# A change to a kernel

A Trainium2 kernel in raw Bass. Each change is traced through the code before it is run; then its result is given, and at the end why.

## The inputs

The reference program's inputs, by name, type and shape:

~~~text
x: float32 [4, 512, 128]
ctx_1024: float32 [4, 32, 128]
mask_BxS2_bk0: bool [4, 32]
mask_BxSxS2_if1: int32 [4, 512, 32]
g_xattn: float32 [4]
g_ffn: float32 [4]
L0_xattn_Wq: float32 [128, 128]
L0_xattn_bq: float32 [128]
L0_xattn_Wk: float32 [128, 128]
L0_xattn_bk: float32 [128]
L0_xattn_Wv: float32 [128, 128]
L0_xattn_bv: float32 [128]
L0_xattn_Wo: float32 [128, 128]
L0_xattn_bo: float32 [128]
L0_ffn_weight: float32 [128, 128]
L0_ffn_bias: float32 [128]
L0_ffn_delta_w: float32 [128, 4]
L0_ffn_delta_act: float32 [1]
L1_xattn_Wq: float32 [128, 128]
L1_xattn_bq: float32 [128]
L1_xattn_Wk: float32 [128, 128]
L1_xattn_bk: float32 [128]
L1_xattn_Wv: float32 [128, 128]
L1_xattn_bv: float32 [128]
L1_xattn_Wo: float32 [128, 128]
L1_xattn_bo: float32 [128]
L1_ffn_Wr: float32 [128, 8]
L1_ffn_br: float32 [8]
L1_ffn_W1: float32 [8, 128, 512]
L1_ffn_b1: float32 [8, 512]
L1_ffn_g1: float32 [8, 512]
L1_ffn_be1: float32 [8, 512]
L1_ffn_W2: float32 [8, 512, 128]
L1_ffn_b2: float32 [8, 128]
L1_ffn_g2: float32 [8, 128]
L1_ffn_be2: float32 [8, 128]
L2_xattn_ln1_g: float32 [128]
L2_xattn_ln1_b: float32 [128]
L2_xattn_ln2_g: float32 [128]
L2_xattn_ln2_b: float32 [128]
L2_xattn_Wq: float32 [128, 1024]
L2_xattn_Wkv: float32 [128, 2048]
L2_xattn_Wo: float32 [1024, 128]
L2_ffn_w_ln1: float32 [128]
L2_ffn_Wq: float32 [128, 1024]
L2_ffn_Wkva: float32 [128, 48]
L2_ffn_Wkvb: float32 [16, 512]
L2_ffn_Wo: float32 [1024, 128]
L2_ffn_w_ln2: float32 [128]
L2_ffn_Wgate: float32 [128, 8]
L2_ffn_expert_bias: float32 [8]
L2_ffn_Wg: float32 [8, 128, 64]
L2_ffn_Wu: float32 [8, 128, 64]
L2_ffn_Wd: float32 [8, 64, 128]
L2_ffn_sWg: float32 [1, 128, 64]
L2_ffn_sWu: float32 [1, 128, 64]
L2_ffn_sWd: float32 [1, 64, 128]
L3_xattn_rms_scale: float32 [128]
L3_xattn_q_w: float32 [4, 128, 32]
L3_xattn_kv_w: float32 [2, 1, 128, 32]
L3_xattn_out_w: float32 [4, 32, 128]
L3_ffn_gate_w: float32 [64, 128]
L3_ffn_gate_bias: float32 [64]
L3_ffn_eg_w: float32 [64, 64, 128]
L3_ffn_eu_w: float32 [64, 64, 128]
L3_ffn_ed_w: float32 [64, 128, 64]
L3_ffn_sg_w: float32 [128, 128]
L3_ffn_su_w: float32 [128, 128]
L3_ffn_sd_w: float32 [128, 128]
~~~

## The kernel

This version passes the check below. Parts that the changes do not touch are left out, as marked.

~~~python
import concourse.bass as bass
from concourse import mybir
from collections import namedtuple
from contextlib import ExitStack
import numpy as np
FP32 = mybir.dt.float32
BF16 = mybir.dt.bfloat16
I32 = mybir.dt.int32
ALU = mybir.AluOpType
ACT = mybir.ActivationFunctionType
AX = mybir.AxisListType
P = 128
B, S, D = 4, 512, 128
T = S // P
K = 32
NK2 = S + K
# ... lines 17 to 20 left out
H2, HD2 = 16, 64
PAIRS = H2 * HD2 // P
LAT, ROPE, NOPE = 16, 32, 32
H3, HD3 = 4, 32
E3, I3, GRP = 64, 64, 8
CH3 = E3 * I3 // 512
SH3 = 128
# ... lines 28 to 35 left out
def record(**fields):
    return namedtuple("Record", fields)(**fields)
def flamingo_kernel(nc, a, at, early_at, out):
    with ExitStack() as ctx:
        sem_sets = ({}, {})
        def sems(parity, *names):
            for n in names:
                if n not in sem_sets[parity]:
                    sem_sets[parity][n] = ctx.enter_context(nc.semaphore(f"{n}_{'even' if parity == 0 else 'odd'}"))
            return record(**{n: sem_sets[parity][n] for n in names})
# ... lines 46 to 50 left out
        experts_3 = ctx.enter_context(nc.semaphore("experts_3_loaded"))
        def sb(name, shape, dt=FP32):
            return ctx.enter_context(nc.sbuf_tensor(name, shape, dt))
        psum = ctx.enter_context(nc.psum_tensor("psum", [P, 8 * 512], FP32))
        def bank(i, n=1):
            return psum[:, 512 * i:512 * (i + n)]
        def chained(eng, sem, start=0):
            count = [start]
            def link(instruction):
                count[0] += 1
                instruction.then_inc(sem, 1)
                eng.wait_ge(sem, count[0])
            return link
        def part(region, offset, shape):
            n = int(np.prod(shape[1:]))
            v = region[0:shape[0], offset:offset + n]
            if len(shape) == 3:
                v = v.rearrange("p (a b) -> p a b", a=shape[1])
# ... lines 69 to 78 stand in the diff
        def early(name, *shape):
            offset, rows = early_at[name]
            return part(region_b, offset, [rows, *shape])
        ident, causal, fold32 = resident("ident", P), resident("causal", P), resident("fold32", 32)
        cos2, sin2 = resident("cos2", S), resident("sin2", S)
# ... lines 84 to 95 left out
        lg1, lb1, lg2, lb2 = (resident(n, 1) for n in ("lg1", "lb1", "lg2", "lb2"))
        wq2, wkv2, wo2 = resident("wq2", H2 * HD2), resident("wkv2", 2 * H2 * HD2), resident("wo2", PAIRS, D)
        wl1, wl2 = resident("wl1", 1), resident("wl2", 1)
        mkva = resident("mkva", LAT + ROPE)
        mkvb = resident("mkvb", 4, 4, 2 * LAT)
        wgate2, bgate2 = resident("wgate2", E8), resident("bgate2", E8)
        wg2, wu2, wd2 = resident("wg2", E8, 64), resident("wu2", E8, 64), resident("wd2", 4, D)
# ... lines 103 to 109 stand in the diff
        mwo = resident("mwo", 4, D)
        w1 = part(region_a, 0, [P, E8, F1])
# ... lines 112 to 117 stand in the diff
        wq0s = sb("wq0s", [P, 1])
        bq1s = sb("bq1s", [P, 1])
# ... lines 120 to 160 left out
        rstd = sb("rstd", [P, T])
        rtmp = sb("rtmp", [P, T])
        rstd2 = sb("rstd2", [P, T])
        xn = sb("xn", [P, T, D])
        xnt = sb("xnt", [P, S])
# ... lines 166 to 187 stand in the diff
        m8b = sb("m8b", [P, T, 8])
        lg = sb("lg", [P, T, E3])
# ... lines 190 to 207 left out
        def over(ap, axis, shape):
            return ap.unsqueeze(axis).broadcast_to(shape)
# ... lines 210 to 228 left out
        def load_inputs(sp, b):
            for dst, src in ((ctx_tok[:, :], a["ctx_1024"][bass.ds(b, 1)].rearrange("o k d -> (o k) d")),
# ... lines 231 to 233 left out
                             (x_in[:, :, :], a["x"][bass.ds(b, 1)].rearrange("o (t p) d -> p (o t) d", p=P))):
                sp.dma_start(dst, src).then_inc(inputs, 16)
        def wait_inputs(sp):
            sp.wait_ge(inputs, 5 * 16)
        s = sems(0, "zeroed", "weights_in", "w2_in", "early_in", "be1_w2", "act", "dve", "pool", "pe", "rows", "wq_ready", "w2_scaled")
# ... lines 239 to 250 stand in the diff
                sp.wait_ge(s.rows, 1)
                sp.wait_ge(s.zeroed, 1)
                for j in range(3):
                    sp.dma_start(b1_rows[E8 * j:E8 * (j + 1), :], b1_parts[:, j, :]).then_inc(s.rows, 16)
                sp.wait_ge(s.w2_scaled, 1)
                sp.dma_start(w2_gained, w2).then_inc(s.w2_scaled, 16)
                sp.wait_ge(s.rows, 49)
# ... lines 258 to 303 left out
            def _(pool):
# ... lines 305 to 321 left out
                nc.gpsimd.tensor_copy(b1_parts[:, 2, :], resid).then_inc(s.rows, 1)
            @block.vector
            def _(dve):
                nc.vector.memset(mqa[:, :, :], 0.0).then_inc(s.dve, 1)
                nc.vector.memset(mqb[:, :, :], 0.0).then_inc(s.dve, 1)
# ... lines 327 to 334 stand in the diff
                dve.wait_ge(s.act, 4)
                link(fp4_quantise(link, fw0[:, :, :], 4, exp2_w[:, :], (big_r, big_r2), red[:, 0:4], red2[:, 0:4]))
# ... lines 337 to 345 left out
                half = HD3 // 2
# ... lines 347 to 364 left out
                nc.vector.tensor_tensor(bias2[:, :], psum[:, 4 * 512:6 * 512], b2, ALU.add)
        def load_experts_1(sp, sem):
            sp.dma_start(w1, a["w1"]).then_inc(sem, 16)
            sp.dma_start(w2, w2_gained).then_inc(sem, 16)
# ... lines 369 to 374 stand in the diff
                nc.vector.bn_stats(stats[:, t, :], src[:, t, :]).then_inc(s.stat, 1)
            for t in range(T):
                dve.wait_ge(s.stat, t + 1)
                nc.vector.bn_aggr(mv[:, t, :], stats[:, t, :]).then_inc(s.mv, 1)
        def norm_rstd(pool, s, second_eps=None):
            pool.wait_ge(s.mv, T)
            link = chained(pool, s.rstd)
            if second_eps is None:
                link(nc.gpsimd.tensor_scalar(rtmp[:, :], mv[:, :, 1], LN_EPS, None, ALU.add))
                nc.gpsimd.tensor_tensor(rstd[:, :], rtmp[:, :], neg_half[:, :], ALU.pow).then_inc(s.rstd, 1)
# ... lines 385 to 387 left out
            nc.gpsimd.tensor_tensor(rstd2[:, :], rtmp[:, :], neg_half[:, :], ALU.pow).then_inc(s.rstd, 1)
        def norm_apply(dve, s, steps, scale, dst, sem, src=x):
            dve.wait_ge(s.rstd, steps)
            for t in range(T):
                nc.vector.tensor_scalar(dst[:, t, :], src[:, t, :], mv[:, t, 0:1], scale[:, t:t + 1],
                                        ALU.subtract, ALU.mult).then_inc(sem, 1)
        def transpose_tokens(pe, s, src, dst, ready=False):
            for t in range(T):
                if not ready:
# ... lines 397 to 405 stand in the diff
                link(nc.vector.tensor_reduce(mx, sc, AX.X, ALU.max))
                nc.vector.tensor_tensor(sc, sc, over(mx, 2, [P, g, K]), ALU.subtract).then_inc(s.shifted, 1)
            if stage == 2:
                dve.wait_ge(s.exp, j + 1)
                link(nc.vector.tensor_reduce(mx, ex, AX.X, ALU.add))
                nc.vector.reciprocal(rs, mx).then_inc(s.rsum, 1)
            if stage in (None, 1):
                dve.wait_ge(s.exp, j + 1)
# ... lines 414 to 422 stand in the diff
            link(nc.vector.tensor_tensor(l8, logits, over(bias[:, :], 1, wide), ALU.add))
            for t in range(T):
                mm = nc.vector.max(m8[:, t, :], lg[:, t, 0:8])
            link(mm)
            nc.vector.tensor_tensor(e8, l8, m8[:, :, 0:1].broadcast_to(wide), ALU.subtract).then_inc(s.gshift, 1)
# ... lines 428 to 431 left out
            link(nc.vector.reciprocal(gsum[:, :], gsum[:, :]))
            nc.vector.tensor_tensor(c8, c8, over(gsum[:, :], 2, wide), ALU.mult).then_inc(s.comb, 1)
        c0 = sems(1, *NORM, "proj", "kv", "blk", "vo", "cstat", "cn", "ct", "cact", "cdve", "cpool", "kvx")
        a0 = sems(0, *NORM, "q", "qt", "sc", "shifted", "exp", "p", "pt", "pts", "y", "dve")
# ... lines 436 to 443 stand in the diff
        def context_block():
            s = c0
            with nc.Block() as block:
                @block.sync
                def _(sp):
                    clear_set(sp, 0)
                    sp.sem_clear(experts_3)
# ... lines 451 to 475 left out
                def _(act):
                    nc.scalar.activation(x[:, :, :], x_in[:, :, :], ACT.Copy)
                    for j, (dst, bias) in enumerate(((kt0, bk0), (vt0, bv0), (kt1, bk1), (vt1, bv1))):
                        act.wait_ge(s.proj, 4)
                        nc.scalar.activation(dst[:, :], bank(0)[:, K * j:K * j + K], ACT.Identity,
# ... lines 481 to 488 stand in the diff
                    nc.scalar.activation(vo1[:, :, :], bank(2).rearrange("p (c d) -> p c d", c=4), ACT.Copy)
                    act.wait_ge(s.vo, 3)
                    nc.scalar.activation(vo3[:, :], bank(4)[:, 0:P], ACT.Copy).then_inc(s.cact, 1)
# ... lines 492 to 535 left out
                    link(nc.vector.tensor_tensor(kt3[:, 1, :], bank(5)[:, K:2 * K], sink3[:, :], ALU.mult))
                    nc.vector.tensor_tensor(kt3[:, 0, :], kt3[:, 0, :], kt3[:, 1, :], ALU.add).then_inc(s.kvx, 1)
# ... lines 538 to 543 stand in the diff
                def _(sp):
                    clear_set(sp, 1 if layer == 0 else 0)
                    if layer == 0:
# ... lines 547 to 553 left out
                def _(dve):
# ... lines 555 to 558 left out
                    if layer == 3:
                        dve.wait_ge(s.q, 2)
                        nc.vector.tensor_tensor(qt[:, :], bank(1), cosq3[:, :], ALU.mult).then_inc(s.cosm, 1)
                        nc.vector.tensor_tensor(pt[:, 0, :], bank(2), sinq3[:, :], ALU.mult).then_inc(s.cosm, 1)
                        dve.wait_ge(s.cosm, 2)
# ... lines 564 to 570 stand in the diff
                                                   op0=ALU.mult, op1=ALU.add)
                @block.scalar
                def _(act):
                    act.wait_ge(s.xt, 1)
                    nc.scalar.activation(xnt[:, :], bank(0), ACT.Copy).then_inc(s.xnt, 1)
                    if layer == 0:
# ... lines 577 to 583 stand in the diff
                def _(pe):
                    transpose_tokens(pe, s, xn, bank(0), ready=(layer == 0))
                    pe.wait_ge(s.xnt, 1)
                    if layer == 0:
# ... lines 588 to 593 left out
                    keys = kt0[:, :] if layer == 0 else kblk3[:, :, :].rearrange("p h k -> p (h k)")
                    for t in range(T):
                        mm = nc.tensor.matmul(bank(3)[:, width * t:width * (t + 1)], qt[:, P * t:P * (t + 1)],
                                              keys, start=True, stop=True)
                    mm.then_inc(s.sc, 1)
# ... lines 599 to 605 stand in the diff
                    for t in range(T):
                        mm = nc.tensor.matmul(bank(5)[:, P * t:P * (t + 1)], pt[0:width, 0, P * t:P * (t + 1)],
# ... lines 608 to 646 left out
        def attention_1():
# ... lines 648 to 650 left out
            with nc.Block() as block:
# ... lines 652 to 655 left out
                def _(pool):
                    norm_rstd(pool, s)
                    for t in range(T - 1):
                        pool.wait_ge(s.rsum, t + 1)
                        ex = probs[:, t, :].rearrange("p (g k) -> p g k", k=K)
# ... lines 661 to 682 left out
                def _(act):
# ... lines 684 to 686 left out
                    nc.scalar.activation(qt[:, :], bank(1), ACT.Identity, bias=bq1s[:, 0:1],
                                         scale=float(HD1) ** -0.5).then_inc(s.qt, 1)
# ... lines 689 to 704 left out
                    def scores(t):
                        nc.tensor.matmul(sc_bank(t), qt[:, P * t:P * (t + 1)],
                                         kblk1[:, :, :].rearrange("p h k -> p (h k)"), start=True,
                                         stop=True).then_inc(s.sc, 1)
                    def turn(t):
                        if t < T - 1:
                            pe.wait_ge(s.p, t + 1)
                        else:
                            pe.wait_ge(s.p_last, 1)
                        if t >= 2:
                            pe.wait_ge(s.pts, t - 1)
                        for c in range(4):
                            mm = nc.tensor.transpose(bank(4 + t % 2)[:, P * c:P * (c + 1)],
                                                     probs[:, t, P * c:P * (c + 1)], ident[:, :])
                        mm.then_inc(s.pt, 1)
                    def values(t):
                        pe.wait_ge(s.pts, t + 1)
                        for c in range(4):
                            mm = nc.tensor.matmul(bank(6)[:, P * t:P * (t + 1)], pt[:, t % 2, P * c:P * (c + 1)],
                                                  vo1[:, c, :], start=(c == 0), stop=(c == 3))
                        mm.then_inc(s.y, 1)
# ... lines 726 to 886 left out
                    def turn(i):
                        pe.wait_ge(s.hn, i + 1)
                        if i >= 2:
                            pe.wait_ge(s.hts, i - 1)
                        for c in range(FC):
                            mm = nc.tensor.transpose(bank(3 + i % 2)[:, P * c:P * (c + 1)],
                                                     hn[:, i % 2, P * c:P * (c + 1)], ident[:, :])
                        mm.then_inc(s.ht, 1)
# ... lines 895 to 915 left out
        def attend(s, spec):
# ... lines 917 to 931 left out
            def scores_of(i):
                if spec.causal:
                    return s_bank(i)[:, 0:keys(i)]
                return s_bank(i).rearrange("p (a k) -> p a k", a=2)[:, :, 0:keys(i) // 2]
            def group_end(i):
                return (i + 1) % (per * T) == 0
            def gpsimd(pool):
                for h in range(2, H2):
                    spec.queries_ready(pool, h)
                    pool.wait_ge(s.qp, h)
                    pool.wait_ge(s.s, T * (h - 1))
                    lo = 64 * (h % 2)
                    nc.gpsimd.tensor_copy(qpad[lo:lo + 64, h % 2, :], qtt[lo:lo + 64, h // 2, :]).then_inc(s.qp, 1)
            def tensor(pe):
# ... lines 946 to 962 left out
                def turn(i):
                    pe.wait_ge(s.pn, i + 1)
                    if i >= 2:
                        pe.wait_ge(s.pev, i - 1)
                    for k in range(min(keys(i), 512) // P):
                        mm = nc.tensor.transpose(t_bank(i)[:, P * k:P * (k + 1)], psb[:, i % 3, P * k:P * (k + 1)],
                                                 ident[:, :])
                    if keys(i) > 512:
                        if i >= 1:
                            pe.wait_ge(s.cev, i)
                        mm = nc.tensor.transpose(c_bank[0:K, 0:P], psb[:, i % 3, 512:512 + K], ident[:, :])
                    mm.then_inc(s.tp, 1)
                def values(i):
# ... lines 976 to 983 left out
                    lo = spec.vw * (h % per)
# ... lines 985 to 1002 left out
            def vector(dve):
                def row_max(i):
                    dve.wait_ge(s.s, i + 1)
                    nc.vector.tensor_reduce(nmax[:, i:i + 1], scores_of(i), AX.X if spec.causal else AX.XY, ALU.max,
                                            negate=True).then_inc(s.mx, 1)
                def normalise(i):
# ... lines 1009 to 1011 left out
                    row = psb[:, i % 3, 0:keys(i)]
                    nc.vector.tensor_scalar(row, row, rinv[:, i:i + 1], None, ALU.mult).then_inc(s.pn, 1)
                def copy_context(i):
                    dve.wait_ge(s.tp, i + 1)
                    if i >= 2:
                        dve.wait_ge(s.o, i - 1)
                    nc.vector.tensor_copy(ptb[0:K, i % 2, 4, :], c_bank[0:K, 0:P]).then_inc(s.cev, 1)
# ... lines 1019 to 1025 left out
            def scalar(act):
                def exps(i):
                    n = keys(i)
                    act.wait_ge(s.mx, i + 1)
                    if i >= 3:
                        act.wait_ge(s.tp, i - 2)
                    row = psb[:, i % 3, 0:n]
                    row = row if spec.causal else row.rearrange("p (a k) -> p a k", a=2)
                    nc.scalar.activation(row, scores_of(i), ACT.Exp, bias=nmax[:, i:i + 1],
                                         accum_out=psum_of[:, i:i + 1]).then_inc(s.ex, 1)
# ... lines 1036 to 1042 left out
                def copy_heads(i):
                    act.wait_ge(s.o, i + 1)
                    nc.scalar.activation(aot[:, i // (per * T), :], o_bank(i), ACT.Copy).then_inc(s.on, 1)
# ... lines 1046 to 1052 left out
            def first_queries(act):
                for h in range(2):
                    lo = 64 * h
                    nc.scalar.activation(qpad[lo:lo + 64, h, :], qtt[lo:lo + 64, 0, :], ACT.Copy).then_inc(s.qp, 1)
# ... lines 1057 to 1060 left out
        with nc.Block() as block:
            @block.vector
            def _(dve):
                nc.vector.tensor_copy(ident_h[:, :], ident[:, :])
                nc.vector.tensor_copy(causal_h[:, :], causal[:, :])
# ... lines 1066 to 1079 stand in the diff
                def _(sp):
# ... lines 1081 to 1091 stand in the diff
                    pe.wait_ge(s.xnt, 1)
                    for n, (kind, c) in enumerate(jobs):
                        w = wq2 if kind == "q" else wkv2
                        if n >= 4:
                            pe.wait_ge(s.ev_act if kind == "q" else s.ev_dve, n // 2 - 1)
                        nc.tensor.matmul(bank(n % 4), w[:, P * c:P * (c + 1)], kvt[:, 0:S], start=True,
                                         stop=True).then_inc(s.pq, 1)
                    for c in range(PAIRS):
                        mm = nc.tensor.matmul(bank(6)[:, K * c:K * (c + 1)], wkv2[:, P * c:P * (c + 1)], kvt[:, S:NK2],
                                              start=True, stop=True)
# ... lines 1102 to 1117 stand in the diff
                    nc.scalar.activation(kvt[:, 0:S], bank(7), ACT.Identity, bias=lb2[:, 0:1],
                                         scale=lg2[:, 0:1]).then_inc(s.xnt, 1)
                    for c in range(PAIRS):
# ... lines 1121 to 1138 stand in the diff
                    norm_apply(dve, s, 2, rstd2, xn, s.xn)
                    for c in range(PAIRS):
                        dve.wait_ge(s.pq, 2 * c + 2)
# ... lines 1142 to 1148 stand in the diff
        def attention_2f():
            s = f2
            spec = record(
                vw=2 * LAT, causal=True, wo=mvo, lag=3, s_banks=1,
                keys=lambda t: P * (t + 1),
                kt=lambda h, lo, hi: ktt[:, 0, lo:hi],
                v=lambda h, k: latv[:, k, :],
                queries_ready=lambda pool, h: pool.wait_ge(s.rot, h // 2 + 2),
                values_ready=lambda pe: pe.wait_ge(s.latv, 1))
            heads = attend(s, spec)
            with nc.Block() as block:
                @block.sync
                def _(sp):
# ... lines 1162 to 1167 stand in the diff
                    pool.wait_ge(s.rstd, 3)
                    nc.gpsimd.tensor_tensor(rstd[:, :], rtmp[:, :], neg_half[:, :], ALU.pow).then_inc(s.rstd, 1)
                    for n in range(PAIRS + 1):
                        pool.wait_ge(s.sinm, n + 1)
                        pool.wait_ge(s.cosm, n + 1)
# ... lines 1173 to 1178 stand in the diff
                    transpose_tokens(pe, s, xn, bank(7))
                    pe.wait_ge(s.xnt, 1)
                    for n in range(PAIRS + 1):
                        if n >= 2:
                            pe.wait_ge(s.cosm, n - 1)
                            pe.wait_ge(s.sinm, n - 1)
# ... lines 1185 to 1193 left out
                    mm.then_inc(s.lat, 1)
                    pe.wait_ge(s.cosm, PAIRS + 1)
                    pe.wait_ge(s.sinm, PAIRS + 1)
                    heads.tensor(pe)
                @block.scalar
                def _(act):
                    act.wait_ge(s.xt, 1)
                    nc.scalar.activation(xnt[:, :], bank(7), ACT.Copy).then_inc(s.xnt, 1)
                    act.wait_ge(s.lat, 1)
# ... lines 1203 to 1208 stand in the diff
                def _(dve):
                    norm_stats(dve, s, x)
                    norm_apply(dve, s, 2, rstd2, xn, s.xn)
                    for n in range(PAIRS + 1):
                        dve.wait_ge(s.pq, n + 1)
                        dst = ktt[:, 0, 0:S] if n == 0 else qtt[:, n - 1, :]
                        if n >= 2:
                            dve.wait_ge(s.rot, n - 1)
                        nc.vector.tensor_tensor(dst, bank(2 * (n % 2)), cos2[:, :], ALU.mult).then_inc(s.cosm, 1)
# ... lines 1218 to 1237 left out
            def gpsimd(pool):
                n = min(32, 2 * len(spec.down))
                nc.gpsimd.tensor_copy(select[:, 0:n, :], over(fold_h[:, 0:n], 2, [96, n, 64])).then_inc(s.select, 1)
# ... lines 1241 to 1285 left out
            def scalar(act):
                for i in range(n_items):
                    m = columns(i)
                    if i == 2:
                        act.wait_ge(s.gt, 1)
                        for half in range(spec.halves):
                            nc.scalar.activation(gate3_t[:, half, :], bank(6 + half)[0:96, :], ACT.Copy).then_inc(s.gts, 1)
                    act.wait_ge(s.g, i + 1)
                    if i >= 2:
                        used(act, i - 2)
                    nc.scalar.activation(hsb[0:m, i % 2, :], bank(i % 2)[0:m, :], ACT.Silu).then_inc(s.silu, 1)
            def vector(dve):
                for i in range(n_items):
                    m = columns(i)
                    dve.wait_ge(s.silu, i + 1)
                    if i >= 2:
                        dve.wait_ge(s.y, i - 1)
                    if i == 0:
                        nc.vector.tensor_tensor(htb[0:m, 0, :], hsb[0:m, 0, :], bank(2)[0:m, :], ALU.mult).then_inc(s.hc, 1)
                        continue
                    nc.vector.tensor_tensor(hn[:, i % 2, :], hsb[:, i % 2, :], bank(2 + i % 2), ALU.mult).then_inc(s.hu, 1)
                    dve.wait_ge(s.hu, i)
                    dve.wait_ge(s.spread, i)
                    nc.vector.tensor_tensor(htb[:, i % 2, :], hn[:, i % 2, :], bank(4 + i % 2), ALU.mult).then_inc(s.hc, 1)
# ... lines 1310 to 1365 left out
        def moe_3(b):
# ... lines 1367 to 1372 left out
            with nc.Block() as block:
# ... lines 1374 to 1423 left out
                def _(pe):
                    transpose_tokens(pe, s, xn, bank(7))
                    pe.wait_ge(s.xnt, 1)
                    for t in range(T):
# ... lines 1428 to 1441 stand in the diff
                    wait_inputs(sp)
                    sp.wait_ge(s.stored, 16)
# ... lines 1444 to 1454 left out
def kernel(**inputs):
# ... lines 1456 to 1467 left out
    rows = np.arange(P)
    def wide(m):
        return np.asarray(m).reshape(m.shape[0], -1)
    def row(v):
# ... lines 1472 to 1474 left out
    def packed(parts):
        at, offset = {}, 0
# ... lines 1477 to 1487 left out
    weights, at = packed({
# ... lines 1489 to 1547 left out
~~~

## The check

Each version is built for the chip and then run in the instruction-level simulator with its race detector on. The run must end, and the outputs must be finite and agree with the reference within bounds. A version can fail by a data race, a semaphore race, a deadlock, NaN or inf, wrong values, a read of memory that it has not written, or a refusal by the build. The simulator fills memory that was never written with NaN and refuses most reads of bytes that still belong to an earlier tile.

## Change 1, to the kernel above

~~~diff
--- before.py
+++ after.py
@@ -69,10 +69,11 @@
             if len(shape) == 4:
                 v = v.rearrange("p (a b c) -> p a b c", a=shape[1], b=shape[2])
             return v
-        weights = sb("weights", [P, a["weights"].shape[1]])
+        ed3_lo, ed3_n = at["ed3"][0], CH3 * 4 * D
+        weights = sb("weights", [P, a["weights"].shape[1] - ed3_n])
         def resident(name, *shape):
             offset, rows = at[name]
-            return part(weights, offset, [rows, *shape])
+            return part(weights, offset if offset < ed3_lo else offset - ed3_n, [rows, *shape])
         region_a = sb("region_a", [P, 5 * H2 * HD2 + PAIRS * NK2])
         region_b = sb("region_b", [P, PAIRS * S])
         region_c = sb("region_c", [P, T * H2 * HD2])
@@ -103,7 +104,7 @@
         sgu2, sd2 = resident("sgu2", 2, 64), resident("sd2", D)
         rs3, wq3, wkv3, wo3 = resident("rs3", 1), resident("wq3", H3, HD3), resident("wkv3", 2, HD3), resident("wo3", D)
         gw3, gb3 = resident("gw3", E3), resident("gb3", E3)
-        ed3, sgu3, sd3 = resident("ed3", CH3 * 4, D), resident("sgu3", 2, SH3), resident("sd3", D)
+        sgu3, sd3 = resident("sgu3", 2, SH3), resident("sd3", D)
         b1, b2 = early("b1", F1), early("b2", E8 * D)
         pick_f = resident("pick", E8)
         mq2, mqt2 = early("mq2", H2, HD2), early("mqt2", 4, D)
@@ -112,6 +113,7 @@
         w2 = part(region_a, E8 * F1, [P, E8 * FC, D])
         eg3 = part(region_a, 0, [P, CH3, 512])
         eu3 = part(region_a, CH3 * 512, [P, CH3, 512])
+        ed3 = part(region_c, 0, [P, CH3 * 4, D])
         gate = sb("gate", [P, 2, 4])
         neg_half = sb("neg_half", [P, T])
         pick = sb("pick", [P, E8, P], BF16)
@@ -166,22 +168,29 @@
         qt = part(region_b, 0, [P, S])
         big = part(region_c, 0, [P, T, 512])
         probs = part(region_c, T * 512, [P, T, 512])
+        big3 = part(region_a, 2 * CH3 * 512, [P, 1, 512])
+        probs3 = part(region_a, 2 * CH3 * 512 + 512, [P, 1, 512])
         pt = sb("pt", [P, 2, 512])
         red = sb("red", [P, T * H1])
         red2 = sb("red2", [P, T * H1])
         qtt = part(region_b, 0, [P, PAIRS, S])
         ktt = part(region_a, 5 * H2 * HD2, [P, PAIRS, NK2])
-        kvt = sb("kvt", [P, NK2])
+        kvt = sb("kvt", [P, NK2 + K])
         vtok = part(region_a, 0, [P, 5, H2 * HD2])
         aot = part(region_c, 0, [P, PAIRS, S])
         mask1 = part(pt[:, 0, :], 0, [P, T, K]).bitcast(I32)
-        psb = sb("psb", [P, 3, NK2])
-        ptb = sb("ptb", [P, 2, 5, P])
+        rows2 = sb("rows2", [P, 3 * 2 * NK2])
+        prob2 = part(rows2, 0, [P, 3, 2 * NK2])
+        psb = part(rows2, 0, [P, 3, NK2])
+        turned = sb("turned", [P, 2 * 2 * T * 256])
+        turned2 = part(turned, 0, [P, 4, T, 256])
+        ptb = part(turned, 0, [P, 2, T, P])
+        qpad = part(turned, 2 * T * P, [P, 2, S])
+        ctx2 = pt
         nmax = sb("nmax", [P, T * H2])
         psum_of = sb("psum_of", [P, T * H2])
         rinv = sb("rinv", [P, T * H2])
         latv = sb("latv", [P, T, 2 * LAT])
-        qpad = sb("qpad", [P, 2, S])
         y1 = sb("y1", [P, T, D])
         x_in = y1
         m8 = sb("m8", [P, T, 8])
@@ -239,12 +248,13 @@
         big_r = big[:, 0, 0:P].rearrange("p (g k) -> p g k", k=32)
         big_r2 = big[:, 1, 0:P].rearrange("p (g k) -> p g k", k=32)
         with nc.Block() as block:
-            piece = a["weights"].shape[1] // 6
+            piece = ed3_lo // 5
             @block.sync
             def _(sp):
-                for j in range(6):
-                    lo, hi = piece * j, (piece * (j + 1) if j < 5 else a["weights"].shape[1])
+                for j in range(5):
+                    lo, hi = piece * j, (piece * (j + 1) if j < 4 else ed3_lo)
                     sp.dma_start(weights[:, lo:hi], a["weights"][:, lo:hi]).then_inc(s.weights_in, 16)
+                sp.dma_start(weights[:, ed3_lo:], a["weights"][:, ed3_lo + ed3_n:]).then_inc(s.weights_in, 16)
                 sp.dma_start(w2, a["w2"]).then_inc(s.w2_in, 16)
                 sp.dma_start(region_b[:, 0:a["early"].shape[1]], a["early"]).then_inc(s.early_in, 16)
                 load_inputs(sp, B - 1)
@@ -327,8 +337,6 @@
                 link = chained(dve, s.dve, 2)
                 nc.vector.memset(mka[:, :, :], 0.0)
                 nc.vector.memset(latv[:, :, :], 0.0)
-                nc.vector.memset(qpad[:, :, :], 0.0)
-                nc.vector.memset(ptb[:, :, 4, :], 0.0)
                 link(nc.vector.memset(mkb[:, :, :], 0.0))
                 dve.wait_ge(s.weights_in, 16 * 6)
                 dve.wait_ge(s.pool, 1)
@@ -369,6 +377,7 @@
         def load_experts_3(sp, sem):
             sp.dma_start(eg3, a["eg3"]).then_inc(sem, 16)
             sp.dma_start(eu3, a["eu3"]).then_inc(sem, 16)
+            sp.dma_start(ed3.rearrange("p c d -> p (c d)"), a["weights"][:, ed3_lo:ed3_lo + ed3_n]).then_inc(sem, 16)
         NORM = ("stat", "mv", "rstd", "xn", "xt", "xnt")
         def norm_stats(dve, s, src):
             for t in range(T):
@@ -397,9 +406,9 @@
                     pe.wait_ge(s.xn, t + 1)
                 mm = nc.tensor.transpose(dst[:, P * t:P * (t + 1)], src[:, t, :], ident[:, :])
             mm.then_inc(s.xt, 1)
-        def softmax_vector(dve, link, s, psum_view, cap, g, j=0, stage=None, done=None):
-            sc = big[:, j, 0:g * K].rearrange("p (g k) -> p g k", k=K)
-            ex = probs[:, j, 0:g * K].rearrange("p (g k) -> p g k", k=K)
+        def softmax_vector(dve, link, s, psum_view, cap, g, j=0, stage=None, done=None, rows=(big, probs)):
+            sc = rows[0][:, j, 0:g * K].rearrange("p (g k) -> p g k", k=K)
+            ex = rows[1][:, j, 0:g * K].rearrange("p (g k) -> p g k", k=K)
             mx, rs = red[:, g * j:g * j + g], red2[:, g * j:g * j + g]
             if stage in (None, 0):
                 link(nc.vector.tensor_tensor(sc, psum_view, cap, ALU.min))
@@ -414,9 +423,9 @@
                 link(nc.vector.tensor_reduce(mx, ex, AX.X, ALU.add))
                 link(nc.vector.reciprocal(rs, mx))
                 nc.vector.tensor_tensor(ex, ex, over(rs, 2, [P, g, K]), ALU.mult).then_inc(done or s.p, 1)
-        def softmax_exp(act, s, g, j=0):
+        def softmax_exp(act, s, g, j=0, rows=(big, probs)):
             act.wait_ge(s.shifted, j + 1)
-            nc.scalar.activation(probs[:, j, 0:g * K], big[:, j, 0:g * K], ACT.Exp).then_inc(s.exp, 1)
+            nc.scalar.activation(rows[1][:, j, 0:g * K], rows[0][:, j, 0:g * K], ACT.Exp).then_inc(s.exp, 1)
         def top2_vector(dve, link, s, logits, bias):
             l8, e8, c8 = lg[:, :, 0:8], lge[:, :, 0:8], comb[:, :, 0:8]
             wide = [P, T, 8]
@@ -436,8 +445,9 @@
         f0 = sems(1, *NORM, "quant", "dve", "y")
         a1 = sems(0, *NORM, "rsum", "p_last", "q", "qt", "sc", "shifted", "exp", "p", "pt", "pts", "y", "dve")
         f1 = sems(1, *NORM, "ygain", "logits", "gshift", "gexp", "comb", "gt", "gts", "h", "relu", "hstat", "hmv", "hrstd", "hn", "ht", "hts", "y", "yb", "yrelu", "ystat", "ymv", "yrstd", "yn", "yg", "acc", "be", "dve", "pool")
-        a2 = sems(0, *NORM, "pq", "ev_act", "ev_dve", "vq", "s", "mx", "ex", "tp", "pev", "cev", "o", "ri", "on", "qp", "pn", "zero", "y")
-        f2 = sems(1, *NORM, "pq", "cosm", "sinm", "rot", "lat", "latv", "s", "mx", "ex", "tp", "pev", "cev", "o", "ri", "on", "qp", "pn", "y", "y1")
+        a2 = sems(0, *NORM, "pq", "ev_act", "ev_dve", "vq", "sa", "sb", "mx", "ex", "ri", "pna", "pnb", "pnc", "ta", "tb", "tc",
+                  "ca", "cb", "cc", "o", "oc", "on", "zero", "y")
+        f2 = sems(1, *NORM, "pq", "cosm", "sinm", "rot", "lat", "latv", "s", "mx", "ex", "tp", "pev", "cev", "o", "ri", "on", "qp", "pn", "zero", "y", "y1")
         e2 = sems(0, *NORM, "logits", "gshift", "gexp", "comb", "select", "zeroed", "parts", "gt", "gts", "spread", "g", "silu", "hu", "hc", "y", "dve")
         a3 = sems(1, *NORM, "q", "cosm", "qt", "sc", "shifted", "exp", "p", "pt", "pts", "y", "dve")
         e3 = sems(0, *NORM, "logits", "sig", "comb", "select", "zeroed", "parts", "gt", "gts", "spread", "g", "silu", "hu", "hc", "y", "dve", "x", "stored")
@@ -481,8 +491,9 @@
                                              bias=bias[:, 0:1]).then_inc(s.kv, 1)
                     act.wait_ge(s.ct, 1)
                     nc.scalar.activation(ctx_nt[:, :], bank(3)[:, 0:K], ACT.Copy).then_inc(s.cact, 1)
-                    nc.scalar.activation(kvt[:, S:NK2], bank(3)[:, K:2 * K], ACT.Identity, bias=lb1[:, 0:1],
-                                         scale=lg1[:, 0:1])
+                    for lo in (S, NK2):
+                        nc.scalar.activation(kvt[:, lo:lo + K], bank(3)[:, K:2 * K], ACT.Identity, bias=lb1[:, 0:1],
+                                             scale=lg1[:, 0:1])
                     act.wait_ge(s.proj, 5)
                     nc.scalar.activation(vt3[:, :], bank(6)[:, 0:K], ACT.Copy).then_inc(s.cact, 1)
                     act.wait_ge(s.vo, 2)
@@ -538,6 +549,7 @@
         def small_attention(s, layer, rstd_eps, heads, scale):
             width = heads * K
             cap = cap0 if layer == 0 else cap3
+            rows = (big, probs) if layer == 0 else (big3, probs3)
             g = T * heads
             with nc.Block() as block:
                 @block.sync
@@ -564,7 +576,7 @@
                         nc.vector.tensor_tensor(qt[:, :], qt[:, :], pt[:, 0, :], ALU.add).then_inc(s.qt, 1)
                     dve.wait_ge(s.sc, 1)
                     softmax_vector(dve, link, s, bank(3)[:, 0:T * width].rearrange("p (g k) -> p g k", k=K),
-                                   over(cap[:, :], 1, [P, g, K]), g)
+                                   over(cap[:, :], 1, [P, g, K]), g, rows=rows)
                     dve.wait_ge(s.y, 1)
                     nc.vector.scalar_tensor_tensor(out=x[:, :, :], in0=bank(5).rearrange("p (t d) -> p t d", t=T),
                                                    scalar=gate[:, 0, layer:layer + 1], in1=x[:, :, :],
@@ -577,7 +589,7 @@
                         act.wait_ge(s.q, 1)
                         nc.scalar.activation(qt[:, :], bank(1), ACT.Identity, bias=wq0s[:, 0:1],
                                              scale=scale).then_inc(s.qt, 1)
-                    softmax_exp(act, s, g)
+                    softmax_exp(act, s, g, rows=rows)
                     act.wait_ge(s.pt, 1)
                     nc.scalar.activation(pt[0:width, 0, :], bank(4)[0:width, :], ACT.Copy).then_inc(s.pts, 1)
                 @block.tensor
@@ -599,7 +611,7 @@
                     pe.wait_ge(s.p, 1)
                     for t in range(T):
                         mm = nc.tensor.transpose(bank(4)[0:width, P * t:P * (t + 1)],
-                                                 probs[:, 0, width * t:width * (t + 1)], ident[:, :])
+                                                 rows[1][:, 0, width * t:width * (t + 1)], ident[:, :])
                     mm.then_inc(s.pt, 1)
                     pe.wait_ge(s.pts, 1)
                     vo = vo0 if layer == 0 else vo3
@@ -1066,14 +1078,25 @@
                 nc.vector.tensor_copy(fold_h[:, :], fold32[:, :])
         def attention_2():
             s = a2
-            spec = record(
-                vw=HD2, causal=False, wo=wo2, lag=2, s_banks=2,
-                keys=lambda t: NK2,
-                kt=lambda h, lo, hi: ktt[:, h // 2, lo:hi],
-                v=lambda h, k: vtok[:, k, HD2 * h:HD2 * (h + 1)],
-                queries_ready=lambda pool, h: pool.wait_ge(s.ev_act, h // 2 + 1),
-                values_ready=lambda pe: pe.wait_ge(s.vq, 10))
-            heads = attend(s, spec)
+            units = PAIRS * T
+            LAG = 2
+            def main_bank(u, j):
+                return 3 * (u % 2) + 2 * j
+            def ctx_bank(u):
+                return 3 * (u % 2) + 1
+            def scores_of(u, j):
+                lo = 1536 * (u % 2) + (NK2 + 448) * j
+                return psum[:, lo:lo + NK2]
+            def heads_of(u, j):
+                return prob2[:, u % 3, NK2 * j:NK2 * (j + 1)]
+            def keys_of(u, j):
+                lo = (NK2 + K) * j
+                return prob2[:, u % 3, lo:lo + S]
+            def ctx_of(u):
+                return prob2[:, u % 3, S:S + 2 * K]
+            def turned_to(u, j):
+                p, t = u // T, u % T
+                return turned2[:, 2 * (t // 2) + j, :, P * (t % 2):P * (t % 2) + P]
             jobs = [(kind, c) for c in range(PAIRS) for kind in ("q", "k")]
             with nc.Block() as block:
                 @block.sync
@@ -1081,11 +1104,17 @@
                     clear_set(sp, 1)
                 @block.gpsimd
                 def _(pool):
-                    nc.gpsimd.memset(vtok[:, 4, :], 0.0).then_inc(s.zero, 1)
+                    nc.gpsimd.memset(vtok[0:2 * K, 4, :], 0.0).then_inc(s.zero, 1)
                     norm_rstd(pool, s, LN_EPS)
-                    pool.wait_ge(s.rstd, 2)
-                    pool.wait_ge(s.zero, 1)
-                    heads.gpsimd(pool)
+                    for u in range(units):
+                        pool.wait_ge(s.ri, u + 1)
+                        for j, done in ((0, s.pna), (1, s.pnb)):
+                            row = keys_of(u, j)
+                            nc.gpsimd.tensor_tensor(row, row, rinv[:, 2 * u + j:2 * u + j + 1].broadcast_to([P, S]),
+                                                    ALU.mult).then_inc(done, 1)
+                        row = ctx_of(u).rearrange("p (j k) -> p j k", j=2)
+                        nc.gpsimd.tensor_tensor(row, row, over(rinv[:, 2 * u:2 * u + 2], 2, [P, 2, K]),
+                                                ALU.mult).then_inc(s.pnc, 1)
                 @block.tensor
                 def _(pe):
                     transpose_tokens(pe, s, xn, bank(7))
@@ -1102,16 +1131,85 @@
                     mm.then_inc(s.pq, 1)
                     for n in range(10):
                         k, half = n // 2, n % 2
-                        rows = P if k < 4 else K
+                        rows = P if k < 4 else 2 * K
+                        tokens = kvt[:, P * k:P * k + rows]
                         if n >= 2:
                             pe.wait_ge(s.vq, n - 1)
-                        nc.tensor.matmul(bank(4 + n % 2)[0:rows, :], kvt[:, P * k:P * k + rows],
+                        nc.tensor.matmul(bank(4 + n % 2)[0:rows, :], tokens,
                                          wkv2[:, H2 * HD2 + 512 * half:H2 * HD2 + 512 * (half + 1)],
                                          start=True, stop=True).then_inc(s.pq, 1)
                     pe.wait_ge(s.ev_act, PAIRS)
                     pe.wait_ge(s.ev_dve, PAIRS + 1)
                     pe.wait_ge(s.vq, 10)
-                    heads.tensor(pe)
+                    def scores(u):
+                        p, t = u // T, u % T
+                        if u >= 2:
+                            pe.wait_ge(s.ex, 2 * (u - 1))
+                        if u >= 3:
+                            pe.wait_ge(s.cc, u - 2)
+                        def piece(j, out, keys):
+                            lo = 64 * j
+                            return nc.tensor.matmul(out, qtt[lo:lo + 64, p, P * t:P * (t + 1)],
+                                                    ktt[lo:lo + 64, p, keys], start=True, stop=True)
+                        a_keys, b_keys = bank(main_bank(u, 0)), bank(main_bank(u, 1))
+                        a_ctx, b_ctx = bank(ctx_bank(u))[:, 0:K], bank(ctx_bank(u))[:, 512 - K:512]
+                        piece(1, b_keys[:, 0:256], slice(0, 256))
+                        piece(0, a_keys[:, 0:256], slice(0, 256))
+                        piece(1, b_keys[:, 256:512], slice(256, 512))
+                        piece(0, a_ctx, slice(S, NK2))
+                        piece(0, a_keys[:, 256:512], slice(256, 512)).then_inc(s.sa, 1)
+                        piece(1, b_ctx, slice(S, NK2)).then_inc(s.sb, 1)
+                    def turn(u, j):
+                        pe.wait_ge(s.pna if j == 0 else s.pnb, u + 1)
+                        if j == 1:
+                            pe.wait_ge(s.ca, u + 1)
+                        elif u >= 1:
+                            pe.wait_ge(s.cb, u)
+                        for k in range(T):
+                            mm = nc.tensor.transpose(bank(6)[:, P * k:P * (k + 1)], keys_of(u, j)[:, P * k:P * (k + 1)],
+                                                     ident[:, :])
+                        mm.then_inc(s.ta if j == 0 else s.tb, 1)
+                    def turn_ctx(u):
+                        pe.wait_ge(s.pnc, u + 1)
+                        pe.wait_ge(s.ex, 2 * min(u + 2, units))
+                        nc.tensor.transpose(bank(ctx_bank(u + 1))[0:2 * K, P:2 * P], ctx_of(u), ident[:, :]).then_inc(s.tc, 1)
+                    def values(p, half, first):
+                        if first:
+                            pe.wait_ge(s.ca, T * p + 2 * half + 2)
+                            pe.wait_ge(s.cb, T * p + 2 * half + 2)
+                            if p >= 1 and half == 0:
+                                pe.wait_ge(s.on, p)
+                        for k in ((0, 1) if first else (2, 3)):
+                            for j in range(2):
+                                lo = HD2 * j
+                                mm = nc.tensor.matmul(bank(7)[lo:lo + HD2, 256 * half:256 * (half + 1)],
+                                                      vtok[:, k, P * p + lo:P * p + lo + HD2], turned2[:, 2 * half + j, k, :],
+                                                      start=(half == 0 and k == 0), stop=(k == 3), skip_group_check=True)
+                        if not first:
+                            mm.then_inc(s.o, 1)
+                    def context(p):
+                        pe.wait_ge(s.cc, T * (p + 1))
+                        nc.tensor.matmul(bank(7), vtok[0:2 * K, 4, P * p:P * (p + 1)], ctx2[0:2 * K, p % 2, :],
+                                         start=False, stop=True, skip_group_check=True).then_inc(s.oc, 1)
+                    for step in range(units + 5):
+                        v = step - 4
+                        if step >= 8 and step % 4 == 0:
+                            context(step // T - 2)
+                        if step < units:
+                            scores(step)
+                        if LAG <= step < units + LAG:
+                            turn(step - LAG, 0)
+                            turn_ctx(step - LAG)
+                        if 0 <= v < units:
+                            values(v // T, v % T // 2, v % 2 == 0)
+                        if LAG <= step < units + LAG:
+                            turn(step - LAG, 1)
+                    pe.wait_ge(s.on, PAIRS)
+                    for t in range(T):
+                        for g in range(PAIRS):
+                            mm = nc.tensor.matmul(bank(0)[:, P * t:P * (t + 1)], aot[:, g, P * t:P * (t + 1)],
+                                                  wo2[:, g, :], start=(g == 0), stop=(g == PAIRS - 1))
+                    mm.then_inc(s.y, 1)
                 @block.scalar
                 def _(act):
                     act.wait_ge(s.xt, 1)
@@ -1121,18 +1219,44 @@
                         act.wait_ge(s.pq, 2 * c + 1)
                         nc.scalar.activation(qtt[:, c, :], bank((2 * c) % 4), ACT.Copy,
                                              scale=float(HD2) ** -0.5).then_inc(s.ev_act, 1)
-                        if c == 1:
-                            act.wait_ge(s.ev_act, 1)
-                            heads.first_queries(act)
-                    for n in range(10):
+                    for n in range(8):
                         k, half = n // 2, n % 2
-                        rows = P if k < 4 else K
                         act.wait_ge(s.pq, 2 + 2 * PAIRS + n)
-                        if n == 8:
-                            act.wait_ge(s.zero, 1)
-                        nc.scalar.activation(vtok[0:rows, k, 512 * half:512 * (half + 1)], bank(4 + n % 2)[0:rows, :],
+                        nc.scalar.activation(vtok[:, k, 512 * half:512 * (half + 1)], bank(4 + n % 2),
                                              ACT.Copy).then_inc(s.vq, 1)
-                    heads.scalar(act)
+                    act.wait_ge(s.zero, 1)
+                    for half in range(2):
+                        act.wait_ge(s.pq, 10 + 2 * PAIRS + half)
+                        for j in range(2):
+                            lo = K * j
+                            mm = nc.scalar.activation(
+                                vtok[lo:lo + K, 4, 512 * half:512 * (half + 1)].rearrange("k (c j d) -> k c j d", j=2, d=HD2)[:, :, j, :],
+                                bank(4 + half)[lo:lo + K, :].rearrange("k (c j d) -> k c j d", j=2, d=HD2)[:, :, j, :], ACT.Copy)
+                        mm.then_inc(s.vq, 1)
+                    def exps(u, j):
+                        act.wait_ge(s.mx, 2 * u + j + 1)
+                        if j == 0 and u >= 3:
+                            act.wait_ge(s.tb, u - 2)
+                            act.wait_ge(s.tc, u - 2)
+                        nc.scalar.activation(heads_of(u, j), scores_of(u, j), ACT.Exp, bias=nmax[:, 2 * u + j:2 * u + j + 1],
+                                             accum_out=psum_of[:, 2 * u + j:2 * u + j + 1]).then_inc(s.ex, 1)
+                    def copy_first(u):
+                        act.wait_ge(s.ta, u + 1)
+                        if u >= T:
+                            act.wait_ge(s.o, u // 2 - 1)
+                        nc.scalar.activation(turned_to(u, 0), bank(6).rearrange("p (k q) -> p k q", q=P),
+                                             ACT.Copy).then_inc(s.ca, 1)
+                    def copy_heads(p):
+                        act.wait_ge(s.oc, p + 1)
+                        nc.scalar.activation(aot[:, p, :], bank(7), ACT.Copy).then_inc(s.on, 1)
+                    for step in range(units + 5):
+                        if step >= 8 and step % 4 == 0:
+                            copy_heads(step // T - 2)
+                        if LAG <= step < units + LAG:
+                            copy_first(step - LAG)
+                        if step < units:
+                            exps(step, 0)
+                            exps(step, 1)
                 @block.vector
                 def _(dve):
                     norm_stats(dve, s, x)
@@ -1142,7 +1266,35 @@
                         nc.vector.tensor_copy(ktt[:, c, 0:S], bank((2 * c + 1) % 4)).then_inc(s.ev_dve, 1)
                     dve.wait_ge(s.pq, 2 * PAIRS + 1)
                     nc.vector.tensor_copy(ktt[:, :, S:NK2], bank(6)[:, 0:K * PAIRS].rearrange("p (c k) -> p c k", k=K)).then_inc(s.ev_dve, 1)
-                    heads.vector(dve)
+                    def row_max(u):
+                        for j, scored in ((0, s.sa), (1, s.sb)):
+                            dve.wait_ge(scored, u + 1)
+                            nc.vector.tensor_reduce(nmax[:, 2 * u + j:2 * u + j + 1], scores_of(u, j), AX.X, ALU.max,
+                                                    negate=True).then_inc(s.mx, 1)
+                    def reciprocals(u):
+                        dve.wait_ge(s.ex, 2 * (u + 1))
+                        nc.vector.reciprocal(rinv[:, 2 * u:2 * u + 2], psum_of[:, 2 * u:2 * u + 2]).then_inc(s.ri, 1)
+                    def copy_second(u):
+                        dve.wait_ge(s.tb, u + 1)
+                        if u >= T:
+                            dve.wait_ge(s.o, u // 2 - 1)
+                        nc.vector.tensor_copy(turned_to(u, 1), bank(6).rearrange("p (k q) -> p k q", q=P)).then_inc(s.cb, 1)
+                    def copy_context(u):
+                        p, t = u // T, u % T
+                        dve.wait_ge(s.tc, u + 1)
+                        if p >= 2:
+                            dve.wait_ge(s.oc, p - 1)
+                        nc.vector.tensor_copy(ctx2[0:2 * K, p % 2, P * t:P * (t + 1)],
+                                              bank(ctx_bank(u + 1))[0:2 * K, P:2 * P]).then_inc(s.cc, 1)
+                    for step in range(units + 4):
+                        if LAG + 1 <= step < units + LAG + 1:
+                            copy_second(step - LAG - 1)
+                        if 1 <= step <= units:
+                            reciprocals(step - 1)
+                        if step < units:
+                            row_max(step)
+                        if LAG <= step < units + LAG:
+                            copy_context(step - LAG)
                     dve.wait_ge(s.y, 1)
                     nc.vector.scalar_tensor_tensor(out=x[:, :, :], in0=bank(0).rearrange("p (t d) -> p t d", t=T),
                                                    scalar=gate[:, 0, 2:3], in1=x[:, :, :], op0=ALU.mult, op1=ALU.add)
@@ -1162,6 +1314,7 @@
                     clear_set(sp, 0)
                 @block.gpsimd
                 def _(pool):
+                    nc.gpsimd.memset(qpad[:, :, :], 0.0).then_inc(s.zero, 1)
                     norm_rstd(pool, s, LN_EPS)
                     pool.wait_ge(s.rstd, 2)
                     nc.gpsimd.tensor_scalar(rtmp[:, :], mv[:, :, 1], LN_EPS, None, ALU.add).then_inc(s.rstd, 1)
@@ -1173,6 +1326,7 @@
                         dst = ktt[:, 0, 0:S] if n == 0 else qtt[:, n - 1, :]
                         nc.gpsimd.tensor_tensor(dst, dst, pt[:, n % 2, :], ALU.add).then_inc(s.rot, 1)
                     pool.wait_ge(s.rot, PAIRS + 1)
+                    pool.wait_ge(s.zero, 1)
                     heads.gpsimd(pool)
                 @block.tensor
                 def _(pe):
@@ -1203,6 +1357,7 @@
                     nc.scalar.activation(latv[:, :, 0:LAT], bank(6)[:, 0:LAT * T].rearrange("p (t l) -> p t l", l=LAT),
                                          ACT.Copy).then_inc(s.latv, 1)
                     act.wait_ge(s.rot, 2)
+                    act.wait_ge(s.zero, 1)
                     heads.first_queries(act)
                     heads.scalar(act)
                 @block.vector
@@ -1428,14 +1583,14 @@
                         mm = nc.tensor.matmul(bank(6)[:, E3 * t:E3 * t + E3], xnt[:, P * t:P * (t + 1)], gw3[:, :],
                                               start=True, stop=True)
                     mm.then_inc(s.logits, 1)
-                    pe.wait_ge(experts_3, 32)
+                    pe.wait_ge(experts_3, 48)
                     work.tensor(pe)
                 @block.sync
                 def _(sp):
                     clear_set(sp, 1)
                     sp.sem_clear(experts_1)
                     load_inputs(sp, b)
-                    sp.wait_ge(experts_3, 32)
+                    sp.wait_ge(experts_3, 48)
                     sp.wait_ge(s.x, 1)
                     sp.dma_start(out[bass.ds(b, 1)].rearrange("o (t p) d -> p (o t) d", p=P),
                                  x[:, :, :]).then_inc(s.stored, 16)
~~~

### Trace

1. Hunks in order.
- `weights` shrinks by `ed3_n` = 8·4·128 = 4096 columns; `resident` shifts later offsets.
- `ed3` moves to `region_c` columns 0..4095; `big3`, `probs3` go to `region_a` 8192..9215.
- `kvt` grows to 576 columns; `rows2` holds `prob2`/`psb`; `turned` holds `turned2`/`ptb`/`qpad`; `ctx2 = pt`.
- The weight load becomes 5 + 1 DMAs; the opening memsets of `qpad` and `ptb` go.
- `load_experts_3` gains a third DMA.
- The softmax helpers take `rows`.
- `a2` gets new semaphores, `f2` gets `zero`.
- Context keys are copied twice into `kvt`.
- `small_attention` layer 3 uses `big3`, `probs3`.
- `attention_2` is rewritten: 32 units, banks 0-2 and 3-5 for scores, 6 for turns, 7 for values.
- `attention_2f` zeroes `qpad` on GpSimd.
- `experts_3` waits go from 32 to 48.

2. Counts. Six weight DMAs still match `16 * 6`; three expert DMAs give 48. `region_a` has 5120 + 4352 = 9472 columns, above 9216. `region_c` has 4096. In `attention_2f` keys reach at most 512, so `ptb` slot 4 is unused in the printed lines; `qpad` readers and writers follow `wait_ge(s.zero, 1)`.

3. Space per partition. `weights` −16384 bytes; `kvt` +128; `rows2` 13056 against 6528; `turned` 16384 against 5120 + 4096. Net −2560 bytes.

4. `ed3` in `region_c` overlaps `aot`, `big` and `probs`. Layer 3 now avoids them through `rows`. The call of `load_experts_3` is left out.

5. Score geometry, even unit. Head 0 spans columns 0..543: bank 0 and `a_ctx` at 512..543. Head 1 starts at 544 + 448 = 992 and ends at 1535: `b_ctx` at 992..1023, then bank 2. In `prob2`, `keys_of(u, 1)` starts at 576, `ctx_of` is 512..575. `vtok` slot 4 keeps head 0 columns in rows 0..31 and head 1 columns in rows 32..63, zero elsewhere. The layout agrees.

6. Bank 7 accumulation. Only `half == 0 and k == 0` starts, once per j, on partitions 0..63 and 64..127. The Trainium skill, "PSUM — Partial Sum Buffer", states that a start clears the written-bits of the whole bank on the quadrants written, and that a later matmul overwrites where the bit is clear. Half 1, k = 0 therefore overwrites columns 256..511, and `context` adds last. In step 8 `context(0)` precedes `values(1, 0, True)`, which waits `s.on >= 1`.

7. Deadlock? TensorE step 2: `scores(2)` needs `ex >= 2`, `turn(0,0)` needs `pna >= 1`, `turn_ctx(0)` needs `ex >= 4`, `turn(0,1)` needs `ca >= 1`. ScalarE step 2 runs `copy_first(0)`, needing only `ta >= 1`; exps of units 0 and 1 came earlier. TensorE step 3: `scores(3)` needs `cc >= 1` from VectorE step 2, after `row_max(2)` and `tc >= 1`, both met in TensorE step 2. Step 4: `values(0,0,True)` needs `cb >= 2`, VectorE step 4's first action, needing `tb >= 2` from step 3. Step 8: `context(0)` needs `cc >= 4`, VectorE step 5. Step 36: `context(7)` needs `cc >= 32`, VectorE step 33. `copy_first(4)` needs `o >= 1`, given in step 5; `copy_first(6)` needs `o >= 2`, given in step 7. No cycle appears.

8. Bank 6 and `prob2` reuse. `turn(u,1)` waits `ca >= u+1`, `turn(u,0)` waits `cb >= u`. `exps(u,0)` waits `tb` and `tc` of unit u−3; `ta` of that unit is covered by ScalarE's earlier `copy_first`. GpSimd waits `ri >= u+1`, which follows both exps. These close.

9. Does the context bank see two engines at once? For unit 0 both heads' scores reach into bank 1. VectorE step 0 runs `row_max(0)`: the j = 0 reduce over columns 0..543 increments `s.mx` to 1. It then passes `dve.wait_ge(scored, 1)` on `s.sb` and reduces columns 992..1535, which begin in bank 1. ScalarE `exps(0, 0)` has only `act.wait_ge(s.mx, 2 * u + j + 1)`, which is `mx >= 1`, and reads columns 0..543, ending in bank 1. No wait relates that activation to the j = 1 reduce: `mx >= 2` guards only `exps(0, 1)`. Both cover all 128 partitions. The Trainium skill, "PSUM — Partial Sum Buffer", states that two different engines on one bank and quadrant collide even when both read and even at disjoint columns. This pair is unordered in every unit.

10. A second pair in bank 1. `s.sa` is incremented on the fifth piece, `a_keys[:, 256:512]`. The sixth, `piece(1, b_ctx, slice(S, NK2)).then_inc(s.sb, 1)`, writes bank 1 columns 480..511 afterwards. VectorE's j = 0 reduce waits `s.sa` only and reads `a_ctx` in bank 1. TensorE write and VectorE read of one bank are unordered, and this pair comes before that of step 9. `exps(0, 0)` is likewise not ordered after `s.sb`.

11. Row tiles. `a_ctx` comes from partitions 0..63 and `b_ctx` from 64..127, both into bank 1, with one matmul between them and no wait. The same skill page warns that different row tiles must not write one bank together. Matmuls end in order, but no semaphore separates these two: a further possible conflict.

12. `turn_ctx(u)` writes `ctx_bank(u + 1)` columns 128..255 after `ex >= 2(u+2)`, so exps of unit u+1 and its reduces are done. `scores(u+3)` waits `cc >= u+1` before rewriting that bank. For unit 0 that is bank 4; `copy_context(0)` reads it between these two waits, alone.

13. Tail. The `wo2` matmuls into bank 0 wait `on >= 8`, which follows `context(7)`, `cc >= 32` and so every exp. Unit 0's writes to banks 0-2 follow `ev_act >= 8`, `ev_dve >= 9` and `vq >= 10`; `vq` counts 8 + 2 = 10.

14. Weighing. Counts, layout, accumulation and slot reuse close, and no cycle exists. The context bank is shared by both heads with waits kept per head: steps 9 and 10 give accesses by two engines to one bank, at disjoint addresses, that nothing orders from unit 0 onward. The careful piece order only makes overlap in time less likely. A detector working by address alone would miss them, which leaves room for a pass. The forecast is a PSUM bank conflict in bank 1.

Verdict before the run: it fails with a data race (chance of passing: 36 in 100).

### Result

The version failed with a data race.

~~~text
PsumBankConflict: PSUM bank conflict (core 0): PE WRITE(psum) and the earlier PE WRITE(psum) both use PSUM bank 1, partitions 0-31, and nothing orders them: the earlier instruction is PE instruction #500 and engine PE is only synchronized with PE instructions through #496. PSUM collision: two Tensor Engine matmuls from different row tiles (stationary operands at SBUF partitions 0 and 64, tiling mode 64x128) write the same PSUM bank quadrant (partitions 0-127 and 0-127) without ordering. The PE array runs different row tiles of one tiling mode concurrently; on trn2 this is NRT error 1004 (PSUM_COLLISION) at 4 or more fp32 columns per matmul and silently wrong sums at 1-2 columns.
Prior Instruction I-2803 :  PE Matmult out=[dt.float32@psum_set+512:[[4096, 128], [1, 32]]] in=[dt.float32@region_a_set+5632:[[9472, 64], [1, 32]], dt.float32@region_b_set:[[4096, 64], [1, 128]]] start_tensor_calc=True stop_tensor_calc=True tile_size=(64, 128) tile_position=(0, 0) 
Current Instruction I-2805 :  PE Matmult out=[dt.float32@psum_set+992:[[4096, 128], [1, 32]]] in=[dt.float32@region_a_set+611840:[[9472, 64], [1, 32]], dt.float32@region_b_set+262144:[[4096, 64], [1, 128]]] start_tensor_calc=True stop_tensor_calc=True tile_size=(64, 128) tile_position=(64, 0)  update:S[sb_even]++1
~~~

## Trying a fix

Step 11 found it: prior I-2803 is unit 0's `a_ctx` (column 512, row 0); current I-2805 is `b_ctx` (column 992, row 64). TensorE must wait on `s.sa` between them. The same bank's pairs in steps 9 and 10 need both heads' waits too.

~~~diff
--- before.py
+++ after.py
@@ -1159,4 +1159,5 @@
                         piece(0, a_ctx, slice(S, NK2))
                         piece(0, a_keys[:, 256:512], slice(256, 512)).then_inc(s.sa, 1)
+                        pe.wait_ge(s.sa, u + 1)
                         piece(1, b_ctx, slice(S, NK2)).then_inc(s.sb, 1)
                     def turn(u, j):
@@ -1235,5 +1236,5 @@
                         mm.then_inc(s.vq, 1)
                     def exps(u, j):
-                        act.wait_ge(s.mx, 2 * u + j + 1)
+                        act.wait_ge(s.mx, 2 * u + 2)
                         if j == 0 and u >= 3:
                             act.wait_ge(s.tb, u - 2)
@@ -1268,6 +1269,6 @@
                     nc.vector.tensor_copy(ktt[:, :, S:NK2], bank(6)[:, 0:K * PAIRS].rearrange("p (c k) -> p c k", k=K)).then_inc(s.ev_dve, 1)
                     def row_max(u):
-                        for j, scored in ((0, s.sa), (1, s.sb)):
-                            dve.wait_ge(scored, u + 1)
+                        dve.wait_ge(s.sb, u + 1)
+                        for j in range(2):
                             nc.vector.tensor_reduce(nmax[:, 2 * u + j:2 * u + j + 1], scores_of(u, j), AX.X, ALU.max,
                                                     negate=True).then_inc(s.mx, 1)
~~~

The fifth piece's `s.sa` covers `a_ctx` before `b_ctx` starts. Both reduces then follow `s.sb`, and both exps follow `mx >= 2 * u + 2`, so the context bank passes from TensorE to VectorE to ScalarE. Every count is produced earlier in the same step, so no cycle is added, and no space is used. The remaining risk is a hidden fault in the rest of the large change, such as `ed3` in `region_c`, whose loading call is not printed. Chance of passing: 77 in 100.

The patched version passed the check.

The run confirms that the patched version passes; it was not run on a chip. The patch cures the fault: a wait on `s.sa` now separates the two row tiles' context writes. The VectorE and ScalarE waits mend steps 9 and 10, but no run tested any hunk alone. Given up are the overlaps of the fifth piece with the sixth, of the j = 0 reduce with the sixth piece, and of `exps(u, 0)` with the j = 1 reduce.

## Why change 1 failed

The rule is in the message and in the Trainium skill, "PSUM — Partial Sum Buffer": different row tiles of one tiling mode must not write one bank and quadrant without synchronisation, and queue order does not supply it. Before the change `kt` passed `ktt[:, h // 2, lo:hi]`, all 128 partitions, so the left-out score matmuls likely used no row tiles. The same page reports error 1004 on trn2 from four fp32 columns per matmul; these write 32.

The trace in hindsight. The lead cause was wrong for this report: step 14 rested on the cross-engine pairs of steps 9 and 10. Step 11 named the reported pair but ranked it "a further possible conflict", although it lies within `scores(0)` and needs no other engine. The report, at disjoint columns, also settles step 14's doubt: the detector does not work by address alone. The pairs of steps 9 and 10 were never reported, so no run shows them by themselves; the patched version orders both. Step 4 left `ed3` open on left-out lines, and the patched version keeps that part unchanged and passes.

To carry over. When matmuls take operands from different start partitions (here 0 and 64), list the PSUM bank of each output: two different row tiles of one tiling mode writing one bank and quadrant conflict even at disjoint columns and with another matmul between them, unless the later one waits until the earlier one has finished.
